# A change to a kernel

A Trainium2 kernel in Tile for eight cores. Each change is traced through the code before it is run; then its result is given, and at the end why.

## The reference

~~~python
import numpy as np
import jax
import jax.numpy as jnp
def _softmax(x, axis=-1):
    return jax.nn.softmax(x, axis=axis)
def _gelu(x):
    return jax.nn.gelu(x, approximate=True)
def _silu(x):
    return jax.nn.silu(x)
def _sigmoid(x):
    return jax.nn.sigmoid(x)
def _layernorm(x, axis=-1, eps=1e-05):
    m = jnp.mean(x, axis=axis, keepdims=True)
    v = jnp.var(x, axis=axis, keepdims=True)
    return (x - m) / jnp.sqrt(v + eps)
def _scatter_add(tgt, idx, src, axis=0):
    return tgt.at[idx].add(src)
def _segment_sum(src, seg, n):
    return jax.ops.segment_sum(src, seg, n)
kernel_name = 'mk_xattn_ffn_d1_seqx_r2_80f759'
def setup_float32(seed: int=0):
    np.random.seed(seed)
    _w = jnp.asarray
    def _rec_inputs():
        import jax
        import jax.numpy as jnp
        _rk = jax.random.key(0)
        x = -0.000125 + 0.9999 * jax.random.normal(jax.random.fold_in(_rk, 1), (8, 100, 512), jnp.float32)
        _lenS = 100 - jax.random.randint(jax.random.fold_in(_rk, 7), (8,), 0, max(1, 100 // 4) + 1, jnp.int32)
        _lenS2 = 722 - jax.random.randint(jax.random.fold_in(_rk, 8), (8,), 0, max(1, 722 // 4) + 1, jnp.int32)
        _ctx_1024P = jax.random.normal(jax.random.fold_in(_rk, 11), (8, 16, 512), jnp.float32)
        _ctx_1024c = jax.random.dirichlet(jax.random.fold_in(_rk, 511), 0.3 * jnp.ones((16,), jnp.float32), (8, 722))
        _ctx_1024t = jnp.einsum('bsk,bkd->bsd', _ctx_1024c, _ctx_1024P)
        _ctx_1024t = _ctx_1024t * jax.lax.rsqrt(jnp.mean(jnp.square(_ctx_1024t)) + 1e-12) * 0.953939
        ctx_1024 = -1.78809e-06 + 0.0312453 * (_ctx_1024t + 0.3 * jax.random.normal(jax.random.fold_in(_rk, 611), (8, 722, 512), jnp.float32))
        return (x, ctx_1024)
    x, ctx_1024 = _rec_inputs()
    def _L0_xattn_setup():
        import jax, jax.numpy as jnp
        import numpy as np
        E, T, H, F = (16, 1024, 512, 2048)
        key = jax.random.key(0)
        kx, k1, k2, k3 = jax.random.split(key, 4)
        s = 1.0 / np.sqrt(H)
        return {'x': jax.random.normal(kx, (E, T, H), dtype=jnp.float32), 'w1': jax.random.normal(k1, (E, F, H), dtype=jnp.float32) * s, 'v1': jax.random.normal(k2, (E, F, H), dtype=jnp.float32) * s, 'w2': jax.random.normal(k3, (E, F, H), dtype=jnp.float32) * s}
    _L0_xattn_all = _L0_xattn_setup()
    _L0_xattn_in = {k: v for k, v in _L0_xattn_all.items() if k in ()}
    del _L0_xattn_all
    def _L0_ffn_setup():
        import jax, jax.numpy as jnp
        import numpy as np
        B, S, D, F, E = (2, 1024, 512, 1024, 16)
        key = jax.random.key(0)
        k = jax.random.split(key, 4)
        scale1 = float(np.sqrt(2.0 / D))
        scale2 = float(np.sqrt(2.0 / F))
        return {'h': jax.random.normal(k[0], (B, S, D), dtype=jnp.float32), 'router_w': jax.random.normal(k[1], (D, E), dtype=jnp.float32) * (1.0 / np.sqrt(D)), 'w1': jax.random.normal(k[2], (E, D, F), dtype=jnp.float32) * scale1, 'b1': jnp.zeros((E, F), dtype=jnp.float32), 'w2': jax.random.normal(k[3], (E, F, D), dtype=jnp.float32) * scale2, 'b2': jnp.zeros((E, D), dtype=jnp.float32)}
    _L0_ffn_all = _L0_ffn_setup()
    _L0_ffn_in = {k: v for k, v in _L0_ffn_all.items() if k in ('router_w', 'w1', 'b1', 'w2', 'b2')}
    del _L0_ffn_all
    return {'x': x, 'ctx_1024': ctx_1024, 'L0_ffn_router_w': _L0_ffn_in['router_w'], 'L0_ffn_w1': _L0_ffn_in['w1'], 'L0_ffn_b1': _L0_ffn_in['b1'], 'L0_ffn_w2': _L0_ffn_in['w2'], 'L0_ffn_b2': _L0_ffn_in['b2']}
def reference_float32(x, ctx_1024, L0_ffn_router_w, L0_ffn_w1, L0_ffn_b1, L0_ffn_w2, L0_ffn_b2):
    import jax
    import jax.numpy as jnp
    def _L0_xattn_ref(x, w1, v1, w2):
        import jax, jax.numpy as jnp
        import numpy as np
        E, T, H, F = (16, 1024, 512, 2048)
        x1 = jnp.einsum('eth,efh->etf', x, w1)
        x2 = jnp.einsum('eth,efh->etf', x, v1)
        h = jax.nn.gelu(x1, approximate=True) * x2
        return jnp.einsum('etf,efh->eth', h, w2)
    def _L0_ffn_ref(h, router_w, w1, b1, w2, b2):
        import jax, jax.numpy as jnp
        import numpy as np
        B, S, D, F, E = (2, 1024, 512, 1024, 16)
        b, s, d = h.shape
        x = h.reshape(-1, d)
        logits = x @ router_w
        assign = jnp.argmax(logits, axis=-1)
        w = jax.nn.sigmoid(jnp.take_along_axis(logits, assign[:, None], axis=1)[:, 0])
        hh = jnp.einsum('nd,edf->nef', x, w1) + b1
        hh = jax.nn.gelu(hh, approximate=False)
        all_out = jnp.einsum('nef,efd->ned', hh, w2) + b2
        out = jnp.take_along_axis(all_out, assign[:, None, None], axis=1)[:, 0, :]
        out = out * w[:, None]
        return out.reshape(b, s, d)
    x = x + _L0_xattn_ref(_layernorm(x, axis=-1), ctx_1024, ctx_1024, ctx_1024)
    x = x + _L0_ffn_ref(_layernorm(x, axis=-1), L0_ffn_router_w, L0_ffn_w1, L0_ffn_b1, L0_ffn_w2, L0_ffn_b2)
    return x
_drawn_inputs = setup_float32
def setup_float32(seed=0):
    import zlib
    import numpy as np
    out = dict(_drawn_inputs(seed))
    spreads = {'L0_ffn_b1': (0.0, 0.416), 'L0_ffn_b2': (0.0, 0.407)}
    factors = {}
    for name, (base, spread) in spreads.items():
        noise = np.random.default_rng([zlib.crc32(name.encode()), seed]).standard_normal(out[name].shape)
        drawn = base * np.exp(spread * noise) if base else spread * noise
        out[name] = jnp.asarray(drawn.astype(out[name].dtype))
    for name, factor in factors.items():
        out[name] = (out[name] * factor).astype(out[name].dtype)
    return out
def setup_inputs():
    return {k: jnp.asarray(v).astype(jnp.bfloat16) for k, v in setup_float32(0).items()}
def reference(**inputs):
    out = reference_float32(**{k: v.astype(jnp.float32) for k, v in inputs.items()})
    return jax.tree.map(lambda v: v.astype(jnp.bfloat16), out)
~~~

## The kernel

This version passes the check below.

~~~python
import concourse.bass as bass
from concourse import mybir
from concourse.expressions import smax, smin
from concourse.replica_groups import get_cc_xor_peer_info
BF = mybir.dt.bfloat16
F32 = mybir.dt.float32
U32 = mybir.dt.uint32
I32 = mybir.dt.int32
ACT = mybir.ActivationFunctionType
ALU = mybir.AluOpType
AX = mybir.AxisListType
ET = mybir.EngineType
G = [list(range(8))]
MESH = ("core_a", "core_b", "hbm")
T, D, S, E, F = 100, 512, 722, 16, 1024
NB = 8
CAP = 256
W = CAP - 2
ROUND = 128
MORE = -(-(NB * T - W) // ROUND)
XW = T + E + 1
LW = 128
def input_shard_spec():
    return {
        "x": (MESH, None, None),
        "ctx_1024": (MESH, None, None),
        "L0_ffn_w1": (MESH, None, None),
        "L0_ffn_b1": (MESH, None),
        "L0_ffn_w2": (MESH, None, None),
    }
def kernel(tc, ins, outs):
    nc = tc.nc
    x, ctx = ins["x"], ins["ctx_1024"]
    rw, w1, b1 = ins["L0_ffn_router_w"], ins["L0_ffn_w1"], ins["L0_ffn_b1"]
    w2, b2 = ins["L0_ffn_w2"], ins["L0_ffn_b2"]
    out = outs[0]
    SB = [min(128, S - 128 * j) for j in range(6)]
    PE, AC, DV = ET.PE, ET.Activation, ET.DVE
    with tc.sbuf_pool(name="sb", bufs=1) as pool, tc.psum_pool(name="ps", bufs=1) as psp, \
            tc.manual_schedule(engines={PE, AC, DV, ET.Pool}):
        def sb(shape, dt, name):
            return pool.tile(shape, dt, name=name)
        def ps(shape, dt, name, bank):
            return psp.tile(shape, dt, name=name, tag=f"b{bank}")
        x_sb = sb([T, D], BF, "x_sb")
        nc.sync.dma_start(out=x_sb[:], in_=x[0])
        xw = sb([128, 4, LW], BF, "xw")
        ctx_sb = sb([128, 6, D], BF, "ctx_sb")
        cf = ctx[0]
        nc.vector.memset(xw[:, :, T + E:], 1.0)
        h = sb([128, 6, LW], BF, "h")
        nc.scalar.dma_start(out=ctx_sb[:, 0:2, :], in_=cf[0:256].rearrange("(q p) d -> p q d", p=128))
        nc.sync.dma_start(out=ctx_sb[:, 2:4, :], in_=cf[256:512].rearrange("(q p) d -> p q d", p=128))
        nc.scalar.dma_start(out=ctx_sb[:, 4, :], in_=cf[512:640])
        rw_sb = sb([128, 4, E], BF, "rw_sb")
        nc.sync.dma_start(out=rw_sb[:], in_=rw[:, :].rearrange("(k p) e -> p k e", p=128))
        nc.sync.dma_start(out=ctx_sb[0:82, 5, :], in_=cf[640:722])
        w1_sb = sb([128, 2, 4, F], BF, "w1_sb")
        w2_sb = sb([128, 2, 8, D], BF, "w2_sb")
        b1_r = sb([16, 128], BF, "b1_r")
        b1_sb = sb([1, 2, F], BF, "b1_sb")
        b2_sb = sb([128, D], BF, "b2_sb")
        zero = sb([128, 512], BF, "zero")
        nc.vector.memset(zero[:], 0.0)
        ones = sb([128, CAP], BF, "ones")
        nc.vector.memset(ones[:], 1.0)
        ones32 = sb([T, 128], F32, "ones32")
        nc.vector.memset(ones32[:], 1.0)
        mhalf = sb([T, 1], F32, "mhalf")
        nc.vector.memset(mhalf[:], -0.5)
        qinc = sb([128, 2 * NB + 1], F32, "qinc")
        nc.vector.memset(qinc[:, 0:1], 1.0)
        qs = sb([128, NB], F32, "qs")
        nc.vector.memset(qs[:], 0.0)
        ohT = sb([128, LW], BF, "ohT")
        nc.vector.memset(ohT[:], 0.0)
        nc.vector.memset(h[:, :, T:], 0.0)
        nc.vector.memset(b2_sb[:], 0.0)
        ctxT = sb([128, 6, 4, 128], BF, "ctxT")
        nc.vector.memset(ctxT[:, 5, :, SB[5]:], 0.0)
        warm_in = sb([128, 1], F32, "warm_in")
        nc.vector.memset(warm_in[:], 0.0)
        dummy = sb([128, 1], F32, "dummy")
        nc.scalar.activation(out=dummy[:], in_=warm_in[:], func=ACT.Gelu_apprx_tanh)
        ident = sb([128, 128], BF, "ident")
        nc.gpsimd.affine_select(out=ident[:], in_=ones[:, :128], pattern=[[-1, 128]], compare_op=ALU.is_equal,
                                fill=0.0, base=0, channel_multiplier=1)
        tri = sb([T, T], BF, "tri")
        nc.gpsimd.affine_select(out=tri[:], in_=ones[:T, :T], pattern=[[1, T]], compare_op=ALU.is_gt,
                                fill=0.0, base=0, channel_multiplier=-1)
        iota_i = sb([128, CAP], I32, "iota_i")
        xall = [sb([128, NB, 256], BF, f"xall{i}") for i in range(2)]
        for i in range(2):
            nc.sync.dma_start(out=xall[i][96:].rearrange("p (a b) f -> p a (b f)", a=4), in_=zero[96:].unsqueeze(1).to_broadcast([32, 4, 512]))
        for e in range(2):
            for i in range(2):
                nc.sync.dma_start(out=w1_sb[:, e, :, i * 512:(i + 1) * 512],
                                  in_=w1[e, :, i * 512:(i + 1) * 512].rearrange("(k p) f -> p k f", p=128))
        nc.sync.dma_start(out=b2_sb[0:E, :], in_=b2[:, :])
        iota0 = sb([T, E], F32, "iota0")
        iotab = sb([128, CAP], BF, "iotab")
        ovf = sb([128, 4, NB * T], BF, "ovf")
        iotac = sb([T, ROUND], BF, "iotac")
        def pool_setup():
            nc.gpsimd.iota(iota_i[:], pattern=[[1, CAP]], base=0, channel_multiplier=0)
            nc.gpsimd.tensor_copy(iota0[:], iota_i[:T, :E])
            nc.gpsimd.tensor_copy(iotab[:], iota_i[:])
            nc.gpsimd.memset(iotab[:, 0:W + 2:W + 1], -1.0)
            nc.gpsimd.memset(ovf[:, :, 0:5 * T + 1:5 * T], 0.0)
            nc.gpsimd.tensor_scalar(out=iotac[:], in0=iota_i[:T, :ROUND], scalar1=1.0, scalar2=None, op0=ALU.add)
        pool_setup()
        def ln_stats(srcs, name):
            st = sb([T, len(srcs), 6], F32, name + "_st")
            for i, src in enumerate(srcs):
                nc.vector.bn_stats(out=st[:, i], in_=src)
            mv = sb([T, 2], F32, name + "_mv")
            nc.vector.bn_aggr(out=mv[:], in_=st[:].rearrange("p a b -> p (a b)"))
            ve = sb([T, 1], F32, name + "_ve")
            nc.vector.tensor_scalar(out=ve[:], in0=mv[:, 1:2], scalar1=1e-5, scalar2=None, op0=ALU.add)
            rstd = sb([T, 1], F32, name + "_rstd")
            pw = nc.gpsimd.tensor_tensor(out=rstd[:], in0=ve[:], in1=mhalf[:], op=ALU.pow)
            nm = sb([T, 1], F32, name + "_nm")
            nc.vector.tensor_scalar(out=nm[:], in0=mv[:, 0:1], scalar1=-1.0, scalar2=None, op0=ALU.mult)
            return mv, rstd, nm, pw
        def warm(n, bank, cols=256):
            z = ps([128, cols], F32, "z", bank)
            for _ in range(n):
                nc.tensor.matmul(z[:], lhsT=zero[:, :128], rhs=zero[:, :cols], start=True, stop=True)
        warm(10, 7)
        xT_ps = ps([128, 4, T], BF, "xT_ps", 3)
        for k in range(4):
            nc.tensor.transpose(xT_ps[:, k], x_sb[:, k * 128:(k + 1) * 128], ident[:T, :T])
        nc.scalar.copy(xw[:, :, :T], xT_ps[:])
        mv1, rstd1, nm1, pw1 = ln_stats([x_sb[:]], "l1")
        nc.sync.dma_start(out=b1_r[:], in_=b1[:, :].rearrange("e (c p) -> (e c) p", p=128))
        nc.sync.dma_start(out=b1_sb[:], in_=b1[:, :].rearrange("(o e) f -> o e f", o=1))
        dg = sb([T, 2, T], F32, "dg")
        nc.vector.tensor_scalar(out=dg[:, 0], in0=ident[:T, :T], scalar1=nm1[:], scalar2=None, op0=ALU.mult)
        mc = sb([128, 2 * T], F32, "mc")
        csn = sb([T, E], F32, "csn")
        x1_ps = [ps([128, 2, XW], F32, f"x1_ps{p}", (4, 5, 3)[p]) for p in range(2)]
        t32 = sb([128, 6, T], F32, "t32")
        g32 = sb([128, 6, T], F32, "g32")
        c32 = sb([128, 6, E + 1], F32, "c32")
        chl = sb([128, 6, 2, E + 1], BF, "chl")
        def ctx_t(j, copy):
            n = SB[j]
            tp = ps([128, 4, 128], BF, "tp", j % 3)
            for k in range(4):
                nc.tensor.transpose(tp[:, k, :n], ctx_sb[:n, j, k * 128:(k + 1) * 128], ident[:n, :n])
            copy(ctxT[:, j, :, :n], tp[:, :, :n])
        def mm1(j):
            for k in range(4):
                nc.tensor.matmul(x1_ps[j // 2][:, j % 2], lhsT=ctxT[:, j, k], rhs=xw[:, k, :XW], start=(k == 0), stop=(k == 3))
        def act1(p, eng):
            xp, s = x1_ps[p], slice(2 * p, 2 * p + 2)
            for i in range(2):
                nc.vector.scalar_tensor_tensor(out=t32[:, 2 * p + i], in0=mc[:, :T], scalar=xp[:, i, T + E:], in1=xp[:, i, :T],
                                               op0=ALU.mult, op1=ALU.add)
            mrb = mc[:, T:2 * T].unsqueeze(1).to_broadcast([128, 2, T])
            nc.vector.tensor_tensor(out=t32[:, s], in0=t32[:, s], in1=mrb, op=ALU.mult)
            def split():
                nc.scalar.copy(c32[:, s], xp[:, :, T:XW])
                nc.scalar.copy(chl[:, s, 0], xp[:, :, T:XW])
            if p:
                split()
            nc.scalar.activation(out=g32[:, s], in_=t32[:, s], func=ACT.Gelu_apprx_tanh)
            if not p:
                split()
            eng.tensor_tensor(out=h[:, s, :T], in0=t32[:, s], in1=g32[:, s], op=ALU.mult)
        def low(s):
            nc.gpsimd.tensor_tensor(out=chl[:, s, 1], in0=c32[:, s], in1=chl[:, s, 0], op=ALU.subtract)
        def x2_part(*js):
            for j in js:
                n = SB[j]
                nc.tensor.matmul(x2_w[:], lhsT=h[:n, j], rhs=ctx_sb[:n, j], start=False, stop=(j == 5))
        def lg_part(*js):
            for j in js:
                n = SB[j]
                for l in range(2):
                    nc.tensor.matmul(lg_w[:], lhsT=h[:n, j], rhs=chl[:n, j, l], start=False, stop=(j == 5 and l == 1))
        vcopy, scopy = nc.vector.tensor_copy, nc.scalar.copy
        nc.vector.tensor_scalar(out=dg[:, 1], in0=ident[:T, :T], scalar1=rstd1[:], scalar2=None, op0=ALU.mult)
        ctx_t(0, scopy)
        ctx_t(1, vcopy)
        ctx_t(2, scopy)
        nc.vector.tensor_copy(xw[:, :, T:T + E], rw_sb[:])
        mc_ps = ps([128, 2 * T], F32, "mc_ps", 3)
        nc.tensor.matmul(mc_ps[:], lhsT=ones32[:], rhs=dg[:], start=True, stop=True)
        nc.vector.tensor_copy(mc[:], mc_ps[:])
        ctx_t(3, scopy)
        mm1(0)
        mm1(1)
        ctx_t(4, scopy)
        ctx_t(5, scopy)
        mm1(2)
        mm1(3)
        x1_ps.append(ps([128, 2, XW], F32, "x1_ps2", 3))
        mm1(4)
        mm1(5)
        act1(0, nc.gpsimd)
        act1(1, nc.gpsimd)
        low(slice(0, 4))
        cs_ps = ps([LW, E], F32, "cs_ps", 6)
        for k in range(4):
            nc.tensor.matmul(cs_ps[:], lhsT=ones[:, :LW], rhs=xw[:, k, T:T + E], start=(k == 0), stop=(k == 3))
        x2_w = ps([LW, D], F32, "x2_ps", 0)
        x2_ps = x2_w[:T]
        nc.tensor.matmul(x2_w[:], lhsT=ident[:T], rhs=x_sb[:], start=True, stop=False)
        lg_w = ps([LW, E + 1], F32, "lg_ps", 4)
        lg_ps = lg_w[:T]
        for k in range(4):
            nc.tensor.matmul(lg_w[:], lhsT=xw[:, k], rhs=xw[:, k, T:XW], start=(k == 0), stop=False)
        act1(2, nc.vector)
        low(slice(4, 6))
        nc.scalar.activation(out=dummy[:], in_=warm_in[:], func=ACT.Gelu)
        nc.vector.tensor_scalar(out=csn[:], in0=cs_ps[:T], scalar1=-1.0 / D, scalar2=None, op0=ALU.mult)
        x2_part(0, 1, 2, 3)
        lg_part(0, 1, 2, 3, 4, 5)
        x2_part(4, 5)
        warm(6, 6, 512)
        oall = sb([T, NB, 2], BF, "oall")
        with tc.collective(replica_groups=G, shared_outs=[oall[:], xall[0][:T], xall[1][:T]], sems=5, stream="o") as cc:
            nm2 = sb([T, 1], F32, "nm2")
            nc.vector.tensor_scalar(out=nm2[:], in0=lg_ps[:, E:], scalar1=-1.0 / D, scalar2=None, op0=ALU.mult)
            lg = sb([T, E], F32, "lg")
            nc.vector.scalar_tensor_tensor(out=lg[:], in0=csn[:], scalar=lg_ps[:, E:], in1=lg_ps[:, :E], op0=ALU.mult, op1=ALU.add)
            sq = sb([T, D], BF, "sq")
            ss = sb([T, 1], F32, "ss")
            nc.scalar.activation(out=sq[:], in_=x2_ps, func=ACT.Square, bias=nm2[:], accum_out=ss[:])
            mx = sb([T, 8], F32, "mx")
            nc.vector.max(mx[:], lg[:])
            mi = sb([T, 8], U32, "mi")
            nc.vector.max_index(mi[:], mx[:], lg[:])
            mif = sb([T, 1], F32, "mif")
            nc.vector.tensor_copy(mif[:], mi[:, 0:1])
            oh = sb([T, E], BF, "oh")
            nc.vector.tensor_scalar(out=oh[:], in0=iota0[:], scalar1=mif[:], scalar2=None, op0=ALU.is_equal)
            var2 = sb([T, 1], F32, "var2")
            nc.gpsimd.tensor_scalar(out=var2[:], in0=ss[:], scalar1=1.0 / D, scalar2=1e-5, op0=ALU.mult, op1=ALU.add)
            rstd2 = sb([T, 1], F32, "rstd2")
            nc.gpsimd.tensor_tensor(out=rstd2[:], in0=var2[:], in1=mhalf[:], op=ALU.pow)
            xn2 = [sb([T, 128], BF, f"xn2{k}") for k in range(4)]
            shift = sb([T, 1], F32, "shift")
            nc.vector.tensor_scalar(out=xn2[0][:], in0=x2_ps[:, :128], scalar1=nm2[:], scalar2=rstd2[:], op0=ALU.add, op1=ALU.mult)
            nc.vector.tensor_tensor(out=shift[:], in0=nm2[:], in1=rstd2[:], op=ALU.mult)
            b1T = sb([128, 16], F32, "b1T")
            bt_ps = ps([128, 16 + T], BF, "bt_ps", 5)
            nc.tensor.transpose(bt_ps[:, :16], b1_r[:], ident[:16, :16])
            nc.tensor.transpose(bt_ps[:E, 16:], oh[:], ident[:T, :T])
            for k in range(1, 4):
                nc.scalar.activation(out=xn2[k][:], in_=x2_ps[:, k * 128:(k + 1) * 128], func=ACT.Identity, scale=rstd2[:], bias=shift[:])
                if k == 1:
                    nc.scalar.copy(ohT[:E, :T], bt_ps[:E, 16:])
                    nc.scalar.copy(b1T[:], bt_ps[:, :16])
            incs = [cc.remote_dma_broadcast_einops(oall[:], oh[:].rearrange("p (s e) -> p s e", s=8), remote_sem=cc.sems[0],
                                                   rearrange="R p S e -> S p R e")]
            xk = [xall[k // 2][:T, :, (k % 2) * 128:(k % 2 + 1) * 128] for k in range(4)]
            for k in range(4):
                incs.append(cc.remote_dma_broadcast_einops(xk[k], xn2[k][:], remote_sem=cc.sems[1 + k], repeat="R p f -> S p R f"))
            for sem, inc, dst in zip(cc.sems, incs, [oall[:]] + xk):
                cc.wait_inc(sem, inc, acquire=[dst])
        part = [sb([128, NB, T], BF, f"part{i}") for i in range(4)]
        yr = [sb([128, NB, T], BF, f"yr{i}") for i in range(4)]
        fall = [sb([T, NB, 256], BF, f"fall{i}") for i in range(2)]
        fin = [sb([T, 256], BF, f"fin{i}") for i in range(2)]
        with tc.collective(replica_groups=G, shared_outs=[t[:] for t in yr + fall], sems=6, stream="r") as cc:
            z = sb([T, 1], F32, "z")
            nc.vector.tensor_scalar(out=z[:], in0=mx[:, 0:1], scalar1=rstd2[:], scalar2=0.5, op0=ALU.mult, op1=ALU.mult)
            th = sb([T, 1], F32, "th")
            gated = nc.scalar.activation(out=th[:], in_=z[:], func=ACT.Tanh)
            def after_tokens(dma):
                tc.add_manual_dep(dma.ins, gated.ins.name,
                                  mybir.DependencyInfo(mybir.DependencyClass.Sync, mybir.DependencyReason.DATA),
                                  reason="the tokens leave first")
            for i in range(2):
                for e in range(2):
                    after_tokens(nc.sync.dma_start(out=w2_sb[:, e, :, i * 256:(i + 1) * 256],
                                                   in_=w2[e, :, i * 256:(i + 1) * 256].rearrange("(k p) f -> p k f", p=128)))
            gps = [ps([128, 2 * CAP], F32, f"gp{k}", (2, 3, 4, 7)[k]) for k in range(4)]
            def clear(k):
                nc.tensor.matmul(gps[k][:], lhsT=zero[:, :128], rhs=zero[:], start=True, stop=True)
            oflat = oall[:].rearrange("p b e -> p e b")
            pc_ps = ps([128, 2, 2 * NB], F32, "pc_ps", 1)
            nc.tensor.matmul(pc_ps[:, 1], lhsT=ones[:T, :128], rhs=oflat, start=True, stop=True)
            nc.tensor.matmul(pc_ps[:T, 0], lhsT=tri[:], rhs=oflat, start=True, stop=True)
            for k in range(4):
                clear(k)
            bb_ps = ps([LW, D], F32, "bb_ps", 5)
            nc.tensor.matmul(bb_ps[:], lhsT=ohT[:], rhs=b2_sb[:], start=True, stop=True)
            nc.vector.tensor_tensor_scan(out=qinc[:, 1:], data0=ones[:, :2 * NB], data1=pc_ps[:, 1], initial=1.0,
                                         op0=ALU.mult, op1=ALU.add)
            oh3 = [oflat[:, e] for e in range(2)]
            q = sb([T, 2 * NB], F32, "q")
            nc.vector.tensor_tensor(out=q[:], in0=pc_ps[:T, 0], in1=qinc[:T, :2 * NB], op=ALU.add)
            edges = sb([1, 8], F32, "edges")
            nc.vector.tensor_scalar(out=edges[:], in0=qinc[0:1, 2::2], scalar1=W + 1.0, scalar2=None, op0=ALU.min)
            fold = sb([T, 1], F32, "fold")
            nc.vector.tensor_scalar(out=fold[:], in0=qinc[:T, NB:NB + 1], scalar1=float(W), scalar2=None, op0=ALU.add)
            q0 = sb([T, NB], F32, "q0")
            q1 = sb([T, NB], F32, "q1")
            fits = sb([T, NB], F32, "fits")
            nc.vector.scalar_tensor_tensor(out=fits[:], in0=q[:, NB:], scalar=float(W), in1=oh3[1], op0=ALU.is_le, op1=ALU.mult)
            nc.vector.tensor_tensor(out=q0[:], in0=q[:, :NB], in1=oh3[0], op=ALU.mult)
            wi = sb([1, 9], I32, "wi")
            nc.vector.tensor_copy(wi[:, 0:4], edges[:, 0:4])
            nc.vector.scalar_tensor_tensor(out=q1[:], in0=q[:, NB:], scalar=fold[:], in1=fits[:], op0=ALU.subtract, op1=ALU.mult)
            nc.vector.tensor_scalar(out=wi[:, 4:8], in0=edges[:, 4:8], scalar1=edges[:, 3:4], scalar2=1.0, op0=ALU.subtract, op1=ALU.add)
            nc.vector.tensor_scalar(out=wi[:, 8:9], in0=qinc[0:1, 2 * NB:], scalar1=-1.0, scalar2=None, op0=ALU.add)
            nc.vector.tensor_tensor(out=qs[:T], in0=q0[:], in1=q1[:], op=ALU.subtract)
            P = sb([128, NB, CAP], BF, "P")
            LAST = 0
            for b in range(NB - 1, -1, -1):
                if b == LAST:
                    dist = sb([128, CAP], BF, f"dist{b}")
                    nc.scalar.activation(out=dist[:], in_=iotab[:], func=ACT.Abs, scale=-1.0, bias=qs[:, b:b + 1])
                    nc.scalar.activation(out=P[:, b], in_=dist[:], func=ACT.Relu, scale=-1.0, bias=1.0)
                else:
                    nc.vector.tensor_scalar(out=P[:, b], in0=iotab[:], scalar1=qs[:, b:b + 1], scalar2=None, op0=ALU.is_equal)
            ci = sb([1, 1], I32, "ci")
            nc.gpsimd.tensor_scalar(out=ci[:], in0=qinc[0:1, 2 * NB:], scalar1=ROUND / 2 - 1.5 - W, scalar2=1.0 / ROUND,
                                    op0=ALU.add, op1=ALU.mult)
            x2 = sb([T, D], F32, "x2")
            nc.scalar.copy(x2[:], x2_ps)
            def load(t, i, n, engines, hi, lo=0):
                _, got = nc.values_load_multi_w_load_instructions(t[0:1, i:i + n], engines=engines, min_val=lo, max_val=hi,
                                                                  skip_runtime_bounds_check_because="bounded where it is made")
                return got
            def shapes(engine, registers, a, b=()):
                engine.move_shape(registers, [[(1, n)] for n in a] + [[(-1, n)] for n in b])
            def side(t, e):
                return t[:, ::-1] if e else t
            gate = sb([T, 1], F32, "gate")
            nc.vector.tensor_scalar(out=gate[:], in0=th[:], scalar1=0.5, scalar2=0.5, op0=ALU.mult, op1=ALU.add)
            res = sb([T, D], F32, "res")
            nc.vector.scalar_tensor_tensor(out=res[:], in0=bb_ps[:T], scalar=gate[:], in1=x2[:], op0=ALU.mult, op1=ALU.add)
            PT = sb([128, 2, NB, T], BF, "PT")
            def slots_to_tokens(m):
                pt = ps([128, NB, T], BF, "pt", m)
                for b in range(NB):
                    nc.tensor.transpose(pt[:, b], P[:T, b, m * 128:(m + 1) * 128], ident[:T, :T])
                nc.vector.tensor_copy(PT[:, m], pt[:])
            xs = [sb([128, 4, CAP], BF, f"xs{e}") for e in range(2)]
            warm(2, 6, 512)
            sr = [[nc.tensor.shape_register(4 * e + i) for i in range(4)] for e in range(2)]
            so = [nc.tensor.shape_register(8 + i) for i in range(2)]
            asr = [nc.scalar.shape_register(i) for i in range(2)]
            shapes(nc.tensor, so, (1, 1))
            *ends, nAB = load(wi, 0, 9, [PE, AC, DV], NB * T)
            shapes(nc.tensor, sr[0], ends[:4])
            shapes(nc.tensor, sr[1], (), ends[4:])
            shapes(nc.scalar, asr, ends[3:4], ends[7:])
            def gather(k, e, pair):
                for b in (2 * pair, 2 * pair + 1):
                    nc.tensor.matmul(side(gps[k][:, :CAP], e).shape_from_register(sr[e][pair]),
                                     lhsT=xall[k // 2][:, b, (k % 2) * 128:(k % 2 + 1) * 128],
                                     rhs=side(P[:, b], e).shape_from_register(sr[e][pair]), start=(b % 2 == 0), stop=(b % 2 == 1))
            P_o = sb([T, NB, ROUND], BF, "P_o")
            q_o = sb([T, NB], F32, "q_o")
            mask = sb([128, 2], F32, "mask")
            xr_o = sb([128, D], BF, "xr_o")
            x_o = sb([128, 4, ROUND], BF, "x_o")
            hr_o = sb([128, 2, F], BF, "hr_o")
            h_o = sb([128, 16, ROUND], BF, "h_o")
            y_o = sb([128, D], BF, "y_o")
            PT_o = sb([128, NB, T], BF, "PT_o")
            sem_o = tc.alloc_semaphore("further")
            def further(rounds, banks):
                V, M, A = nc.vector, nc.tensor, nc.scalar
                phases = []
                def phase(engine, *steps):
                    phases.append((engine, steps))
                def rows_of_tokens():
                    for i in range(2):
                        for b in range(NB):
                            last = M.matmul(banks[0][:, i * 256:(i + 1) * 256], lhsT=P_o[:, b], rhs=xall[i][:T, b],
                                            start=(b == 0), stop=(b == NB - 1))
                    return last
                def expert_of_slot():
                    for b in range(NB):
                        last = M.matmul(banks[1][:, 0:2], lhsT=P_o[:, b], rhs=oall[:, b], start=(b == 0), stop=(b == NB - 1))
                    return last
                def turned(bank, srcs, n, w):
                    for i, src in enumerate(srcs):
                        last = M.matmul(banks[bank][:, i * w:(i + 1) * w], lhsT=src, rhs=ident[:n, :n], start=True, stop=True)
                    return last
                def up(e, i):
                    M.matmul(banks[2 * e + i][:], lhsT=ones[0:1, :ROUND], rhs=b1_sb[:, e, i * 512:(i + 1) * 512], start=True, stop=False)
                    for k in range(4):
                        last = M.matmul(banks[2 * e + i][:], lhsT=x_o[:, k], rhs=w1_sb[:, e, k, i * 512:(i + 1) * 512],
                                        start=False, stop=(k == 3))
                    return last
                def down():
                    for i in range(16):
                        last = M.matmul(banks[0][:], lhsT=h_o[:, i], rhs=w2_sb[:, i // 8, i % 8], start=(i == 0), stop=(i == 15))
                    return last
                def back(c, g):
                    return M.matmul(banks[2 * (c % 2) + g][:, :4 * T], lhsT=y_o[:, c * 128:(c + 1) * 128],
                                    rhs=PT_o[:, 4 * g:4 * g + 4], start=True, stop=True)
                def add(c, g):
                    o = ovf[:, c, 4 * T * g:4 * T * (g + 1)]
                    return V.tensor_tensor(out=o, in0=o, in1=banks[2 * (c % 2) + g][:, :4 * T], op=ALU.add)
                ei = [(e, i) for e in range(2) for i in range(2)]
                phase(V, *[lambda b=b: V.tensor_scalar(out=P_o[:, b], in0=iotac[:], scalar1=q_o[:, b:b + 1], scalar2=None,
                                                       op0=ALU.is_equal) for b in range(NB)])
                phase(M, rows_of_tokens, expert_of_slot,
                      *[lambda g=g: turned(2 + g, [P_o[:, 4 * g + b] for b in range(4)], T, T) for g in range(2)])
                phase(V, lambda: V.tensor_copy(xr_o[:], banks[0][:]), lambda: V.tensor_copy(mask[:], banks[1][:, 0:2]),
                      *[lambda g=g: V.tensor_copy(PT_o[:, 4 * g:4 * g + 4].rearrange("p b t -> p (b t)"), banks[2 + g][:, :4 * T])
                        for g in range(2)])
                phase(M, lambda: turned(0, [xr_o[:, k * 128:(k + 1) * 128] for k in range(4)], 128, 128))
                phase(V, lambda: V.tensor_copy(x_o[:].rearrange("p k n -> p (k n)"), banks[0][:]))
                phase(M, *[lambda e=e, i=i: up(e, i) for e, i in ei])
                phase(A, *[lambda e=e, i=i: A.activation(out=hr_o[:, e, i * 512:(i + 1) * 512], in_=banks[2 * e + i][:],
                                                         func=ACT.Gelu, scale=mask[:, e:e + 1]) for e, i in ei])
                phase(M, *[lambda e=e, i=i: turned(2 * e + i, [hr_o[:, e, i * 512 + c * 128:i * 512 + (c + 1) * 128] for c in range(4)],
                                                   128, 128) for e, i in ei])
                phase(A, *[lambda e=e, i=i: A.copy(h_o[:, 8 * e + 4 * i:8 * e + 4 * i + 4].rearrange("p c n -> p (c n)"),
                                                   banks[2 * e + i][:]) for e, i in ei])
                phase(M, down)
                phase(A, lambda: A.copy(y_o[:], banks[0][:]))
                for half in range(2):
                    cg = [(2 * half + c, g) for c in range(2) for g in range(2)]
                    phase(M, *[lambda c=c, g=g: back(c, g) for c, g in cg])
                    phase(V, *[lambda c=c, g=g: add(c, g) for c, g in cg])
                phase(V, lambda: V.tensor_scalar(out=q_o[:], in0=q_o[:], scalar1=-float(ROUND), scalar2=None, op0=ALU.add))
                total = sum(len(steps) for _, steps in phases)
                with nc.Fori(0, rounds, engines=[PE, AC, DV]) as i:
                    count = 0
                    for engine, steps in phases:
                        engine.wait_ge(sem_o, i * total + count)
                        for step in steps:
                            step().then_inc(sem_o, 1)
                        count += len(steps)
            with tc.If(nAB > W):
                shapes(nc.tensor, so, (5 * T, 3 * T))
                (rounds,) = load(ci, 0, 1, [PE, AC, DV], MORE, 1)
                nc.vector.memset(ovf[:], 0.0)
                nc.vector.tensor_tensor(out=q0[:], in0=q[:, :NB], in1=oh3[0], op=ALU.mult)
                nc.vector.tensor_tensor(out=q1[:], in0=q[:, NB:], in1=oh3[1], op=ALU.mult)
                nc.vector.scalar_tensor_tensor(out=q_o[:], in0=q0[:], scalar=-float(W), in1=q1[:], op0=ALU.add, op1=ALU.add)
                banks = [ps([128, 2 * CAP], F32, "bank_o", k) for k in (5, 6, 0, 1)]
                with tc.tile_critical(name="further", sync_engine=DV):
                    further(rounds, banks)
            for ks in ((0, 1), (2,), (3,)):
                for pair in range(3, -1, -1):
                    for k in ks:
                        for e in range(2):
                            gather(k, e, pair)
            for k in range(4):
                gp = gps[k]
                nc.scalar.activation(out=xs[0][:, k].shape_from_register(asr[0]), in_=gp[:, :CAP].shape_from_register(asr[0]), func=ACT.Copy)
                nc.vector.tensor_copy(xs[1][:, k], gp[:, :CAP])
            slots_to_tokens(0)
            hT = [sb([128, 8, CAP], BF, f"hT{e}") for e in range(2)]
            order = [(c + 1 - e, e) for c in range(-1, 8) for e in range(2) if 0 <= c + 1 - e < 8]
            for n, (c, e) in enumerate(order):
                if n == 11:
                    slots_to_tokens(1)
                i = n % 6
                hp = gps[i][:, :CAP] if i < 4 else ps([128, CAP], F32, "hp", i + 1)[:]
                for k in range(4):
                    nc.tensor.matmul(side(hp, e).shape_from_register(sr[e][3]), lhsT=w1_sb[:, e, k, c * 128:(c + 1) * 128],
                                     rhs=side(xs[e][:, k], e).shape_from_register(sr[e][3]), start=(k == 0), stop=(k == 3))
                nc.scalar.activation(out=side(hT[e][:, c], e).shape_from_register(asr[e]), in_=side(hp, e).shape_from_register(asr[e]),
                                     func=ACT.Gelu, bias=b1T[:, 8 * e + c:8 * e + c + 1])
            ysb = sb([128, 2, 4, 128], BF, "ysb")
            yT = sb([128, 4, CAP], BF, "yT")
            def stage2(c):
                y = gps[c][:, :CAP]
                for e in range(2):
                    for k in range(8):
                        nc.tensor.matmul(side(y, e).shape_from_register(sr[e][3]), lhsT=w2_sb[:, e, k, c * 128:(c + 1) * 128],
                                         rhs=side(hT[e][:, k], e).shape_from_register(sr[e][3]), start=(k == 0), stop=(k == 7))
                nc.vector.tensor_copy(yT[:, c], y)
            def y_rows(c):
                tp = ps([128, 2, 128], BF, "typ", c % 2)
                for m in range(2):
                    nc.tensor.transpose(tp[:, m], yT[:, c, m * 128:(m + 1) * 128], ident[:])
                scopy(ysb[:, :, c], tp[:])
            def ungather(c):
                for g, (b0, bz) in enumerate(((0, 5), (5, NB))):
                    up = ps([128, bz - b0, T], F32, "up", ((2, 3), (4, 5), (6, 2), (3, 4))[c][g])
                    for m in range(2):
                        nc.tensor.matmul(up[:], lhsT=ysb[:, m, c], rhs=PT[:, m, b0:bz], start=(m == 0), stop=False)
                    o = ovf[:, c, b0 * T:bz * T]
                    nc.tensor.matmul(up[:].rearrange("p b t -> p (b t)").shape_from_register(so[g]), lhsT=ident[:],
                                     rhs=o.shape_from_register(so[g]), start=False, stop=True)
                    (vcopy if g else scopy)(part[c][:, b0:bz], up[:])
            stage2(0)
            stage2(1)
            y_rows(0)
            stage2(2)
            y_rows(1)
            ungather(0)
            stage2(3)
            y_rows(2)
            ungather(1)
            y_rows(3)
            ungather(2)
            ungather(3)
            def to_rank0(H):
                sem = cc.sems[4 + H]
                scopy(fall[H][:, 0], fin[H][:])
                for arm in tc.SwitchCoreId([ET.Pool, ET.SP], n=128):
                    r = arm.logical % 8
                    peers = [get_cc_xor_peer_info(arm.logical - r + q, q, node_id_4=arm.node_id_4) for q in range(8)]
                    if r == 0:
                        cc.wait_inc(sem, sum(bin(p.peer_dma_mask).count("1") for p in peers[1:]), acquire=[fall[H][:]])
                        nc.sync.dma_start(out=out[:, :, H * 256:(H + 1) * 256].rearrange("b t d -> t b d"), in_=fall[H][:])
                    else:
                        p = peers[r]
                        cc.remote_dma(fall[H][:, r], fin[H][:], remote_sem=sem, pid=p.peer_pid,
                                      routing_id=p.peer_routing_id, dma_engine_mask=p.peer_dma_mask)
            for c in range(4):
                inc = cc.remote_dma_broadcast_einops(yr[c][:], part[c][:], remote_sem=cc.sems[c], rearrange="R p S f -> S p R f")
                cc.wait_inc(cc.sems[c], inc, acquire=[yr[c][:]])
            for p, bank in (((0, 1), 7), ((2,), 0), ((3,), 1)):
                sm = ps([T, len(p), 128], F32, "sm", bank)
                for j, c in enumerate(p):
                    for b in range(NB):
                        nc.tensor.matmul(sm[:, j], lhsT=yr[c][:, b], rhs=ident[:], start=(b == 0), stop=(b == NB - 1))
                lo, hi, H = p[0] * 128, (p[-1] + 1) * 128, p[0] // 2
                nc.vector.scalar_tensor_tensor(out=fin[H][:, lo - 256 * H:hi - 256 * H], in0=sm[:].rearrange("t c d -> t (c d)"),
                                               scalar=gate[:], in1=res[:, lo:hi], op0=ALU.mult, op1=ALU.add)
                if p[-1] % 2:
                    to_rank0(H)
~~~

## The check

Each version is built for the chip and then run in the instruction-level simulator with its race detector on. The run must end, and the outputs must be finite and agree with the reference within bounds. A version can fail by a data race, a semaphore race, a deadlock, NaN or inf, wrong values, a read of memory that it has not written, or a refusal by the build. The simulator fills memory that was never written with NaN and refuses most reads of bytes that still belong to an earlier tile. Tile gives a tile its slot at its first write; tiles of one tag take their slots in the order in which the code first writes them, while other ready work may be reordered; a deadlock over slots is found when the kernel is built. The race detector takes semaphore waits and drains, with what follows from them, as order. Queue order serves between TensorE's matmuls and transposes, except in the row-tile case below; on another engine it does not order a compute instruction's write after an earlier compute instruction's read, whatever the distance. It also counts as data races, when nothing orders them, two engines on one PSUM bank and 32-partition quadrant, reads included; two matmuls from different row tiles of one tiling mode into one bank and quadrant; and two Pool instructions in which different Q7 cores both read or both write the same 16 partitions, the cores being counted from each operand's start partition. A wait on an engine's compute instruction covers its earlier compute instructions. Most reads of SBUF or PSUM bytes last written under another tensor's name are refused, padding included.

## Change 1, to the kernel above

~~~diff
--- before.py
+++ after.py
@@ -15,7 +15,7 @@
 T, D, S, E, F = 100, 512, 722, 16, 1024
 NB = 8
 CAP = 256
-W = CAP - 2
+W = 64
 ROUND = 128
 MORE = -(-(NB * T - W) // ROUND)
 XW = T + E + 1
@@ -329,7 +329,7 @@
             def shapes(engine, registers, a, b=()):
                 engine.move_shape(registers, [[(1, n)] for n in a] + [[(-1, n)] for n in b])
             def side(t, e):
-                return t[:, ::-1] if e else t
+                return t[:, :W + 2][:, ::-1] if e else t
             gate = sb([T, 1], F32, "gate")
             nc.vector.tensor_scalar(out=gate[:], in0=th[:], scalar1=0.5, scalar2=0.5, op0=ALU.mult, op1=ALU.add)
             res = sb([T, D], F32, "res")
~~~

### Trace

1. The diff by hunk.
 - Hunk 1: `W` goes from 254 to 64. It feeds `MORE`, the `iotab` memset, `edges`, `fold`, `fits`, `ci`, `tc.If(nAB > W)` and `q_o`. `CAP` stays 256, so no tile, tag or bank changes size.
 - Hunk 2: `side(t, 1)` reverses the first 66 columns rather than all 256. It touches `gps`, `P`, `xs[1]`, `hp`, `hT[1]` and `y`.

2. Constants. `MORE` = ceil(736/128) = 6 (it was 5). The memset slice `0:W + 2:W + 1` is 0:66:65, so columns 0 and 65 of `iotab` become -1. Columns 66..255 keep 66..255; before, column 255 was the last and held -1.

3. Slots. The scan starts at 1, so `q` counts from 1 over expert 0, then expert 1. An expert 0 token takes column q. For expert 1, `fold` = n0+1+64 and qs = 65+n0-q, so its first token (q = n0+1) takes 64 and the last that fits (q = 64) takes n0+1. The reversed view starts at pad 65, then 64, and agrees with this. With the old 256-wide reversal it would not.

4. Register counts. Take n0 = 40, n1 = 60. `edges[3]` = 41, `edges[7]` = min(101, 65) = 65, and `wi[7]` = 65-41+1 = 25. Expert 0 covers 0..40; expert 1 covers 65 down to 41. They are disjoint. With n0 = 90: `edges[3]` = 65, `wi[4:8]` = 1, so expert 0 covers 0..64 and expert 1 only column 65. With a small total, columns between them stay untouched.

5. Does an expert 0 token beyond W leak? `q0` has no `fits` mask. q = 65 finds -1 and matches nothing; q = 70 matches column 70, so `P` has a one there. `gather` reads at most 65 columns from 0, or inside 0..65 reversed, so column 70 is not gathered. `slots_to_tokens` does carry it into `PT`. The other factor is `ysb` row 70, from `yT`, from `gps[c]` column 70. `clear(k)` wrote zero to all 512 columns; gather, `hp` and `stage2` write only 0..65; `start` clears bits, not data, as the Trainium skill's PSUM page states. The product is one times zero: harmless.

6. Expert 1 tokens beyond W have `fits` 0, hence qs = 0, which `iotab` nowhere contains. On `b == LAST`, |0-(-1)| = 1 and Relu gives 0. Closed.

7. Unwritten reads. `xs[0]` is written over `asr[0]` columns and read by the same count; `xs[1]` is copied whole from zeroed `gps`. `hT[1]` is written through `side` with `asr[1]` and read through `side` with `sr[1][3]`, both `ends[7]` columns. The `hp` tiles in banks 5 and 6 are read over exactly the columns just written. The start offset, element 65, is aligned to bf16 and fp32.

8. Gather order. Pairs run 3 to 0, each with its own start. A lower pair overwrites the zero prefix that the higher one left. With edges capped at 65 in several pairs, the lower overwrites the full range; later tokens there have no column within it. Correct.

9. The overflow branch now matters: 800 tokens over 8 cores average 100 a core, above 64. `ci` = (nAB-64+63.5)/128: 1 over gives 0.504, 128 over gives 1.496, 129 over gives 1.504; rounding to nearest gives 1, 1, 2. The load bounds 1..6 hold. `q_o` = q-64 for own tokens, -64 for others; `iotac` is 1..128, so exactly q > 64 match, each in one round.

10. Order in `further`. Steps total 8+4+1+4+... = 52. V waits for 0, M for 8, V for 12; in round 1 V waits for 52, which includes the `q_o` update. Every phase waits for all earlier steps, so `banks` reuse and `hr_o` rewrites are ordered, and no wait can be met by other increments. The multi-matmul steps increment on the last; the Trainium skill says matmuls complete in program order. Banks 5, 6, 0, 1 do not touch `gps` in 2, 3, 4, 7.

11. Does the K = 1 bias matmul before K = 128 ones in `up` collide? They are not two row tiles of one tiling mode: the K = 128 one takes the whole array.

12. Values. Masked `Gelu` gives 0 for the other expert, `b1` comes through `ones`, and `b2` is already in `res`. `so` = (500, 300) reads the memset `ovf` entire. Each token is in either the main path or one round.

13. Weighing: the riskiest new access is `P` beyond column 65, closed by `clear`'s zeros; the residual risk is the now heavily used overflow loop. The forecast is a pass.

Verdict before the run: it passes the check (chance of passing: 83 in 100).

### Result

The version passed the check.

## Why change 1 passed

A near version gave wrong values:

~~~text
AssertionError: relative error 1.350186e-01 > 2e-2
assert 0.1350186143555781 < 0.02
~~~

From that version to this one:

~~~diff
--- before.py
+++ after.py
@@ -330,5 +330,5 @@
                 engine.move_shape(registers, [[(1, n)] for n in a] + [[(-1, n)] for n in b])
             def side(t, e):
-                return t[:, ::-1] if e else t
+                return t[:, :W + 2][:, ::-1] if e else t
             gate = sb([T, 1], F32, "gate")
             nc.vector.tensor_scalar(out=gate[:], in0=th[:], scalar1=0.5, scalar2=0.5, op0=ALU.mult, op1=ALU.add)
~~~

The weakest place is where the two experts share one slot range. Expert 0 fills columns upward from pad 0. Expert 1 is numbered downward by `fold` = `qinc[:T, NB:NB + 1]` + `float(W)`, so its first token takes column W = 64, with pad W + 1 = 65 set to -1 in `iotab`. The matmuls and activations for expert 1 walk `side(t, 1)` with a count from `edges`, which is capped at `W + 1.0`. A reversed view must therefore start at column 65; `t[:, :W + 2][:, ::-1]` does.

The near version kept `t[:, ::-1]`, which starts at column 255 of a 256-wide tile. With at most 65 columns per expert, its walk never gets below column 191, while `P` holds the kept expert 1 tokens at columns up to 64. Their one-hot entries are missed, so those tokens likely lose their expert output. That fits its message, `relative error 1.350186e-01 > 2e-2`: finite and wrong. With W = 254 both forms coincide, since W + 2 = 256.

Tokens past W go to `further` through `q_o`. Expert 0's stray one-hots past column 65 meet the zeros of `clear(k)`, which the walks 0..65 leave in place. The rule comes from the code.

On a chip. No chip run of this version is shown, and a pass in the simulator leaves that open.

The trace in hindsight. Steps 3 and 4 decided it: pad 65, then 64, with disjoint walks 0..40 and 65..41 for n0 = 40, n1 = 60.

Step 2, "it was 5", holds: ceil(546/128) = 5.

Step 10 is false in "Steps total 8+4+1+4+... = 52". The phases are 8, 4, 4, 1, 1, 4, 4, 4, 4, 1, 1, 4, 4, 4, 4 and 1, which make 53. Also "V waits for 0, M for 8, V for 12" fits 8+4, but the second V phase has 4 steps, so the sum shown skips a term; round 1 starts at 53. The ordering argument stands, as the code computes `total` itself.

Step 9 guessed that the integer write rounds to nearest. The pass settles the loop's order and values for this input.

To carry over. When a slot limit shrinks inside a tile that keeps its width, check that every reversed view starts at the new last slot, where the numbering and pads put it, and that stray one-hots past the limit meet columns that hold zeros.
